# Moving the adjacency count-overflow test from VectorE scans of the fp8 codes to a ScalarE Relu with accumulator on the PSUM counts

A Trainium2 kernel in raw Bass, reviewed for correctness before it was run.

## The reference

~~~python
import numpy as np
import jax
import jax.numpy as jnp
def _softmax(x, axis=-1):
    return jax.nn.softmax(x, axis=axis)
def _gelu(x):
    return jax.nn.gelu(x, approximate=True)
def _silu(x):
    return jax.nn.silu(x)
def _sigmoid(x):
    return jax.nn.sigmoid(x)
def _layernorm(x, axis=-1, eps=1e-05):
    m = jnp.mean(x, axis=axis, keepdims=True)
    v = jnp.var(x, axis=axis, keepdims=True)
    return (x - m) / jnp.sqrt(v + eps)
def _scatter_add(tgt, idx, src, axis=0):
    return tgt.at[idx].add(src)
def _segment_sum(src, seg, n):
    return jax.ops.segment_sum(src, seg, n)
kernel_name = 'mk_gnn_resnorm_d2_gnn_r32_9b8321'
def setup_inputs(seed: int=0):
    np.random.seed(seed)
    _w = jnp.asarray
    def _rec_inputs():
        import jax
        import jax.numpy as jnp
        _gk = jax.random.key(seed)
        x = -0.0003713 + 1 * jax.random.normal(jax.random.fold_in(_gk, 1), (3125, 128), jnp.float32)
        _s = jax.random.randint(jax.random.fold_in(_gk, 2), (50000,), 0, 3125, jnp.int32)
        _d = jax.random.randint(jax.random.fold_in(_gk, 3), (50000,), 0, 3125, jnp.int32)
        _loop = jnp.arange(3125, dtype=jnp.int32)
        src = jnp.concatenate([_s, _d, _loop])
        dst = jnp.concatenate([_d, _s, _loop])
        _o = jnp.argsort(dst, stable=True)
        src = src[_o]
        dst = dst[_o]
        edge_type_8 = jax.random.randint(jax.random.fold_in(_gk, 13), (103125,), 0, 8, jnp.int32)
        edge_weight = jax.random.uniform(jax.random.fold_in(_gk, 14), (103125,), jnp.float32, 0.0, 1)
        return (x, src, dst, edge_type_8, edge_weight)
    x, src, dst, edge_type_8, edge_weight = _rec_inputs()
    def _L0_gnn_setup():
        import jax, jax.numpy as jnp
        import numpy as np
        N = 3125
        E = 50000
        D = 128
        L = 3
        OUT = 128
        key = jax.random.key(seed)
        ks = jax.random.split(key, 6)
        x = jax.random.normal(ks[0], (N, D), dtype=jnp.float32)
        edge_index = jax.random.randint(ks[1], (2, E), 0, N, dtype=jnp.int64)
        s = 1.0 / np.sqrt(D)
        conv_w = jax.random.normal(ks[2], (L, D, D), dtype=jnp.float32) * s
        conv_b = jax.random.normal(ks[3], (L, D), dtype=jnp.float32) * 0.01
        lin_w = jax.random.normal(ks[4], (OUT, D * (L + 1)), dtype=jnp.float32) * (1.0 / np.sqrt(D * (L + 1)))
        lin_b = jax.random.normal(ks[5], (OUT,), dtype=jnp.float32) * 0.01
        return {'x': x, 'edge_index': edge_index, 'conv_w': conv_w, 'conv_b': conv_b, 'lin_w': lin_w, 'lin_b': lin_b}
    _L0_gnn_all = _L0_gnn_setup()
    _L0_gnn_in = {k: v for k, v in _L0_gnn_all.items() if k in ('conv_w', 'conv_b', 'lin_w', 'lin_b')}
    del _L0_gnn_all
    def _L1_gnn_setup():
        import jax, jax.numpy as jnp
        import numpy as np
        N_NODES = 50000
        N_EDGES = 25000
        N_RELS = 8
        N_BASES = 4
        IN_FEAT = 128
        OUT_FEAT = 128
        key = jax.random.key(seed)
        k = jax.random.split(key, 7)
        x = jax.random.normal(k[0], (N_NODES, IN_FEAT), dtype=jnp.float32)
        edge_norm = jax.random.uniform(k[1], (N_EDGES,), dtype=jnp.float32)
        bases = jax.random.normal(k[2], (N_BASES, IN_FEAT, OUT_FEAT), dtype=jnp.float32) * 0.05
        w_comp = jax.random.normal(k[3], (N_RELS, N_BASES), dtype=jnp.float32)
        edge_src = jax.random.randint(k[4], (N_EDGES,), 0, N_NODES, dtype=jnp.int32)
        edge_dst = jax.random.randint(k[5], (N_EDGES,), 0, N_NODES, dtype=jnp.int32)
        edge_type = jax.random.randint(k[6], (N_EDGES,), 0, N_RELS, dtype=jnp.int32)
        return {'x': x, 'edge_norm': edge_norm, 'bases': bases, 'w_comp': w_comp, 'edge_src': edge_src, 'edge_dst': edge_dst, 'edge_type': edge_type}
    _L1_gnn_all = _L1_gnn_setup()
    _L1_gnn_in = {k: v for k, v in _L1_gnn_all.items() if k in ('bases', 'w_comp')}
    del _L1_gnn_all
    return {'x': x, 'src': src, 'dst': dst, 'edge_type_8': edge_type_8, 'edge_weight': edge_weight, 'L0_gnn_conv_w': _L0_gnn_in['conv_w'], 'L0_gnn_conv_b': _L0_gnn_in['conv_b'], 'L0_gnn_lin_w': _L0_gnn_in['lin_w'], 'L0_gnn_lin_b': _L0_gnn_in['lin_b'], 'L1_gnn_bases': _L1_gnn_in['bases'], 'L1_gnn_w_comp': _L1_gnn_in['w_comp']}
def reference(x, src, dst, edge_type_8, edge_weight, L0_gnn_conv_w, L0_gnn_conv_b, L0_gnn_lin_w, L0_gnn_lin_b, L1_gnn_bases, L1_gnn_w_comp):
    import jax
    import jax.numpy as jnp
    def _L0_gnn_ref(x, edge_index, conv_w, conv_b, lin_w, lin_b):
        import jax, jax.numpy as jnp
        import numpy as np
        N = 3125
        E = 50000
        D = 128
        L = 3
        OUT = 128
        n = x.shape[0]
        loop = jnp.arange(n, dtype=edge_index.dtype)
        src = jnp.concatenate([edge_index[0], loop])
        dst = jnp.concatenate([edge_index[1], loop])
        deg = jax.ops.segment_sum(jnp.ones_like(src, dtype=x.dtype), dst, num_segments=n)
        dinv = jnp.where(deg > 0, jax.lax.rsqrt(deg), 0.0)
        norm = (dinv[src] * dinv[dst])[:, None]
        def gcn_conv(h, W, b):
            hw = h @ W.T
            msg = hw[src] * norm
            agg = jax.ops.segment_sum(msg, dst, num_segments=n)
            return agg + b
        h_list = [x]
        for l in range(conv_w.shape[0]):
            h = jax.nn.elu(gcn_conv(h_list[l], conv_w[l], conv_b[l]))
            h = h + h_list[l]
            h_list.append(h)
        node_repr = jnp.concatenate(h_list, axis=1)
        return node_repr @ lin_w.T + lin_b
    def _L1_gnn_ref(x, edge_norm, bases, w_comp, edge_src, edge_dst, edge_type):
        import jax, jax.numpy as jnp
        import numpy as np
        N_NODES = 50000
        N_EDGES = 25000
        N_RELS = 8
        N_BASES = 4
        IN_FEAT = 128
        OUT_FEAT = 128
        N = x.shape[0]
        R = w_comp.shape[0]
        W = jnp.einsum('rb,bio->rio', w_comp, bases)
        msg = x[edge_src] * edge_norm[:, None]
        seg = edge_type * N + edge_dst
        agg = jax.ops.segment_sum(msg, seg, num_segments=R * N)
        agg = agg.reshape(R, N, -1)
        out = jnp.einsum('rni,rio->no', agg, W)
        return out
    edge_index = jnp.stack([src, dst])
    x = _layernorm(x + _L0_gnn_ref(x, edge_index, L0_gnn_conv_w, L0_gnn_conv_b, L0_gnn_lin_w, L0_gnn_lin_b), axis=-1)
    x = _layernorm(x + _L1_gnn_ref(x, edge_weight, L1_gnn_bases, L1_gnn_w_comp, src, dst, edge_type_8), axis=-1)
    return x
_drawn_inputs = setup_inputs
def setup_inputs(seed=0):
    import zlib
    import numpy as np
    out = dict(_drawn_inputs(seed))
    spreads = {}
    factors = {'L0_gnn_conv_b': 3.571, 'L0_gnn_lin_b': 3.657}
    for name, (base, spread) in spreads.items():
        noise = np.random.default_rng([zlib.crc32(name.encode()), seed]).standard_normal(out[name].shape)
        drawn = base * np.exp(spread * noise) if base else spread * noise
        out[name] = jnp.asarray(drawn.astype(out[name].dtype))
    for name, factor in factors.items():
        out[name] = (out[name] * factor).astype(out[name].dtype)
    return out
~~~

## The kernel before

This version passed the check below.

Parts that the change does not touch are left out, as marked.

~~~python
import concourse.bass as bass
from concourse import mybir
from contextlib import ExitStack
def build_program(nc, x, src, dst, etype, eweight, conv_w, conv_b, lin_w, lin_b, bases, w_comp, out):
    fp32, bf16 = mybir.dt.float32, mybir.dt.bfloat16
    i32, u32 = mybir.dt.int32, mybir.dt.uint32
    ALU = mybir.AluOpType
    ACT = mybir.ActivationFunctionType
    AX = mybir.AxisListType
    ds = bass.ds
    P = 128
    N, D = x.shape
    E = src.shape[0]
    LAYERS = conv_w.shape[0]
    RELS, NB = w_comp.shape
    BLK = 125
    NBLK = N // BLK
    ROWL = E // BLK
    TILES = -(-E // P)
    TPB = 33
    NCHK = -(-TILES // TPB)
    LTILES = TILES - TPB * (NCHK - 1)
    LNODES = N - P * (NCHK - 1)
    PADN = 4095
    assert N == NBLK * BLK and E == ROWL * BLK and 0 < LNODES <= P
    BW = 5
    QW = BW * NBLK
    WIN = 256
    WUSE = WIN - 1
    UB = 5
    NBUK = UB * P
    SSTEP = 165
    NSMP = E // SSTEP // BLK
    GRP = 4
    GN = GRP * BW
    NGRP = -(-(N // BW) // GRP)
    CH = 480
    GPC = CH // GN
    NCH = -(-N // CH)
    LASTG = NGRP - GPC * (NCH - 1)
    CW = [CH] * (NCH - 1) + [N - CH * (NCH - 1)]
    SW = [CH] * (NCH - 1) + [LASTG * GN]
    COFF = [CH * NBLK * c for c in range(NCH)]
    ADJ = COFF[-1] + NBLK * SW[-1]
    UBT = 4
    NUB = -(-NBLK // UBT)
    WN = 48
    WBACK = 21
    LO = [P * j // TPB - WBACK for j in range(TPB)]
    MAGIC = 12582912.0
    EPS = 1e-5
    BIG = 6 * P
    TURNS = [0] + [(GPC if c < NCH - 1 else LASTG) // GRP - 1 for c in range(1, NCH)]
    MOSTS = [sum(TURNS[0:c + 1]) for c in range(NCH)] + [sum(TURNS) + 1]
    TAILR = TILES - BIG
    LEFT = E - (TILES - 1) * P
    ctx = ExitStack()
    with ctx:
        def sb(name, shape, dt):
            return ctx.enter_context(nc.sbuf_tensor(name, shape, dt))
        def sem(name):
            return ctx.enter_context(nc.semaphore(name))
        arena = sb("arena", [P, ADJ], bf16)
        hT = sb("hT", [P, N], fp32)
        dinv_all = sb("dinv_all", [P, N], fp32)
        u = sb("u", [P, NBLK, 3, D], bf16)
# ... lines 67 to 71 left out
        ones = sb("ones", [P, P], bf16)
        onesf = sb("onesf", [P, 1], fp32)
        dinv_col = sb("dinv_col", [P, NBLK], fp32)
        thr_g = sb("thr_g", [P, UB], fp32)
        idx_s = sb("idx_s", [P, UB], u32)
        idx_w = sb("idx_w", [P, UB], u32)
        pos = sb("pos", [P, 3, UB], fp32)
        deg = sb("deg", [P, UB, BW], fp32)
        flag = sb("flag", [P, 1], i32)
        epst = sb("epst", [P, 1], fp32)
        compB = sb("compB", [P, RELS * NB], fp32)
        adj = arena[:, ADJ // 2:ADJ].bitcast(mybir.dt.float8e5)
        adj_codes = arena[:, ADJ // 2:ADJ].bitcast(mybir.dt.uint8)
        CODE8 = 0x48
        def carve(byte, cols, dt, size):
            return arena[:, byte // 2:(byte + cols * size) // 2].bitcast(dt)
        dstP = carve(0, ROWL, i32, 4)
        thr = carve(3300 + 28, NBUK, fp32, 4)
        cmp = arena[:, 3200:3200 + UB * NBUK].rearrange("p (k g) -> p k g", k=UB)
        samp = carve(12800, 32, fp32, 4)
        swin = carve(13056, UB * SSTEP, i32, 4).rearrange("p (b e) -> p b e", b=UB)
        swinf = carve(16384, UB * SSTEP, fp32, 4).rearrange("p (b e) -> p b e", b=UB)
        EW = UB * WIN
        dwin = carve(20480, EW, i32, 4).rearrange("p (b e) -> p b e", b=UB)
        ewin = carve(25600, EW, i32, 4).rearrange("p (b e) -> p b e", b=UB)
        dwf = carve(30720, EW, fp32, 4).rearrange("p (b e) -> p b e", b=UB)
# ... lines 98 to 100 left out
        RAW = 7 * P
# ... lines 102 to 106 left out
        dlT = carve(114048, TILES, fp32, 4)
        inT = carve(117376, TILES, fp32, 4)
        wst = carve(121600, LAYERS * D, fp32, 4).rearrange("p (l d) -> p l d", l=LAYERS)
        lst = carve(123392, (LAYERS + 1) * D, fp32, 4)
        iota_f = carve(126976, P, fp32, 4)
        xst = carve(COFF[-1] * 2, NBLK * D, fp32, 4).rearrange("p (s d) -> p s d", s=NBLK)
        SLOTS = 4
        uflat = arena[:, 50304 // 2:(50304 + 7168 + 16384) // 2]
        sT = [uflat[:, 1280 * a:1280 * (a + 1)] for a in range(2)]
        identb = arena[:, 47616 // 2:47616 // 2 + P]
        totals = carve(47872, 4, fp32, 4)
        flagf = carve(47904, 4, fp32, 4)
        most = sb("most", [P, 40], fp32)
        largest = sb("largest", [P, 1], fp32)
        OHC = 2 * P * GRP * 2
        hot = [[uflat[:, 3584 + OHC * (2 * s + a):3584 + OHC * (2 * s + a + 1)].rearrange("p (j v t) -> p j v t", v=P, t=2)
                for a in range(2)] for s in range(SLOTS // 2)]
        iota_v = uflat[:, 2560:2560 + 2 * P].rearrange("p (v t) -> p v t", t=2)
        RB = CH * NBLK * 2
        h_old = [carve(RB * l, N, fp32, 4) for l in range(LAYERS)]
        basesS = carve(12544, NB * D, fp32, 4).rearrange("p (b d) -> p b d", b=NB)
        srcI = carve(14592, TILES, u32, 4)
        dl = carve(17920, TILES, fp32, 4)
        wE = carve(RB + 12544, TILES, fp32, 4)
        tyE = carve(RB + 15872, TILES, fp32, 4)
        linbB = carve(RB + 19200, D, fp32, 4)
        coef = carve(3 * RB, TILES * NB, fp32, 4).rearrange("p (t b) -> p t b", b=NB)
        relw = carve(3 * RB + 13312, TILES, fp32, 4)
        xb = carve(4 * RB, NBLK * D, fp32, 4).rearrange("p (s d) -> p s d", s=NBLK)
        acc = carve(4 * RB + 12800, NB * P, fp32, 4)
        carry = carve(4 * RB + 14848, NB * P, fp32, 4)
# ... lines 138 to 148 left out
        MS = 3
# ... lines 150 to 171 left out
        table_d = nc.dram_tensor("table_scratch", [N, D], fp32, kind="Internal").ap()
        dinv_d = nc.dram_tensor("dinv_scratch", [NBUK * BW], fp32, kind="Internal").ap()
        edge_d = [nc.dram_tensor(f"edge_scratch{a}", [P, TILES], dt, kind="Internal").ap()
                  for a, dt in enumerate((fp32, u32, fp32, fp32, fp32))]
        h_d = [nc.dram_tensor(f"h_scratch{l}", [P, N], fp32, kind="Internal").ap() for l in range(LAYERS)]
        x1_d = nc.dram_tensor("x1_scratch", [N, D], fp32, kind="Internal").ap()
        ps = ctx.enter_context(nc.psum_tensor("ps", [P, 8, 512], fp32))
# ... lines 179 to 195 left out
        s_sq = sem("sqrt_ready")
        s_dinv = sem("dinv_ready")
        s_dinvd = sem("dinv_stored")
        s_dinvl = sem("dinv_columns_loaded")
        s_dinva = sem("dinv_rows_loaded")
        s_dl = sem("window_places_ready")
        s_edst = sem("edges_stored")
        s_tot = sem("totals_ready")
        s_totp = sem("totals_summed")
        s_hot = sem("onehots_ready")
        s_blk = sem("bucket_blocks_ready")
        s_adj = sem("adjacency_written")
        s_most = sem("largest_counts_known")
        s_w = sem("hw_ready")
        s_uf = sem("u_scaled")
        s_hi = sem("u_part0")
        s_r1 = sem("u_rest1")
        s_mid = sem("u_part1")
        s_u = sem("u_ready")
        s_agg = sem("aggregated")
        s_rd = sem("aggregate_read")
        s_exp = sem("exp_ready")
        s_h = sem("h_ready")
        s_hs = sem("h_stored")
        s_back = [sem(f"reloaded{r}") for r in range(6)]
# ... lines 221 to 270 left out
        GG = TPB // 3
        NJ = 2 + 8 + NCH + 6
# ... lines 273 to 280 left out
        GC = UBT * BLK
        GW = [min(N, GC * (c + 1)) - GC * c for c in range(NUB)]
        PASSES = 1 + LAYERS + NB
# ... lines 284 to 300 left out
        def general_pool(pool):
            pool.wait_ge(s_x1d, 16 * NUB)
            nc.gpsimd.iota(g_iota[:, :], pattern=[[1, N]], base=0, channel_multiplier=0, allow_small_or_imprecise_dtypes=True).then_inc(e_io, 1)
            nc.gpsimd.memset(g_rows[:, :], 1.0).then_inc(e_io, 1)
            nc.gpsimd.memset(g_zero[:, :], 0.0).then_inc(e_io, 1)
            nc.gpsimd.memset(g_nop[:, :], 0.0).then_inc(e_nop, 1)
            for p in range(1, PASSES):
                table = table_d if p <= LAYERS else x1_d
# ... lines 309 to 312 left out
                with pool.Fori(0, TILES) as t:
                    pool.wait_ge(e_idx, t + (TILES * (p - 1) + 1))
                    pool.wait_ge(e_nop, t + (TILES * (p - 1) + 1))
                    nc.gpsimd.tensor_tensor(g_nop[:, 0:1], epst[:, 0:1], epst[:, 0:1], ALU.add).then_inc(e_nop, 1)
                    nc.gpsimd.indirect_dma_start(out=g_rows[:, :], out_offset=None, in_=table,
                                                 in_offset=bass.IndirectOffsetOnAxis(ap=g_idx1[:, 0:1], axis=0)).then_inc(e_ga[p - 1], 16)
        def general_act(act):
            act.wait_ge(e_mm, TILES + 1)
            for c in range(NUB):
                ins = nc.scalar.activation(dinv_all[:, GC * c:GC * c + GW[c]], ps[:, c, 0:GW[c]], ACT.Sqrt, bias=onesf[:, 0:1])
                ins.then_inc(e_sq, 1)
            for l in range(LAYERS):
                for c in range(NUB):
                    act.wait_ge(e_min, NUB * l + c + 1)
                    nc.scalar.activation(work[:, 1, 0:GW[c]], work[:, 1, 0:GW[c]], ACT.Exp).then_inc(e_exp, 1)
            for r in range(2):
                act.wait_ge(e_var, r + 1)
                nc.scalar.activation(g_std[0:BLK, 0:NBLK], g_mv[0:BLK, :, 1], ACT.Sqrt, bias=epst[0:BLK, 0:1]).then_inc(e_std, 1)
        def general_dve(dve, link):
            V = nc.vector
# ... lines 333 to 342 left out
            def onehots(p):
                with dve.Fori(0, TILES) as t:
                    dve.wait_ge(e_mm, t + ((TILES + 1) * p + 1))
                    if p > 0:
                        V.tensor_copy(g_idx1[:, 0:1], g_src[:, ds(t, 1)]).then_inc(e_idx, 1)
                    if p <= LAYERS:
                        V.tensor_scalar(g_hot[:, :], g_iota[:, :], g_dst[:, ds(t, 1)], None, ALU.is_equal).then_inc(e_hot, 1)
# ... lines 350 to 410 left out
        def general_pe(pe):
            T = nc.tensor
# ... lines 413 to 467 left out
        def _(sp):
# ... lines 469 to 513 left out
            FULL = P * (NCHK - 1)
# ... lines 515 to 517 left out
            with sp.If(covered == 1):
# ... lines 519 to 521 left out
                with sp.Fori(0, NCHK - 1) as c:
                    sp.wait_ge(s_y, c + 1)
                    sp.dma_start(out_v[ds(c, 1), :, :].rearrange("s p d -> (s p) d"), ystage[:, 0, :]).then_inc(s_out, 16)
                sp.wait_ge(s_y, NCHK)
                sp.dma_start(out[FULL:N, :], ystage[0:LNODES, 0, :]).then_inc(s_out, 16)
# ... lines 527 to 529 left out
        @block.gpsimd
        def _(pool):
            for a in range(4):
                nc.gpsimd.memset(raws[a][:, 6, :], PADN if a == 0 else 0).then_inc(s_pad, 1)
            nc.gpsimd.iota(thr[:, :], pattern=[[BW, NBUK]], base=0, channel_multiplier=0, allow_small_or_imprecise_dtypes=True).then_inc(s_iota, 1)
            nc.gpsimd.iota(thr_g[:, :], pattern=[[BW * P, UB]], base=0, channel_multiplier=BW, allow_small_or_imprecise_dtypes=True).then_inc(s_iota, 1)
            nc.gpsimd.iota(iota_f[:, :], pattern=[[1, P]], base=0, channel_multiplier=-1, allow_small_or_imprecise_dtypes=True).then_inc(s_iota, 1)
            nc.gpsimd.iota(iota_v[:, :, :], pattern=[[1, P], [0, 2]], base=0, channel_multiplier=0, allow_small_or_imprecise_dtypes=True).then_inc(s_iota, 1)
            nc.gpsimd.iota(baseT[:, :], pattern=[[P, TILES]], base=0, channel_multiplier=0, allow_small_or_imprecise_dtypes=True).then_inc(s_iota, 1)
            nc.gpsimd.memset(ones[:, :], 1.0).then_inc(s_const, 1)
            nc.gpsimd.memset(onesf[:, :], 1.0).then_inc(s_const, 1)
            nc.gpsimd.memset(epst[:, :], EPS).then_inc(s_const, 1)
            nc.gpsimd.memset(dwin[:, :, WUSE:WIN], 0).then_inc(s_const, 1)
            nc.gpsimd.memset(ewin[:, :, WUSE:WIN], 0).then_inc(s_const, 1)
            edges_of = [a.rearrange("(n o) -> n o", o=1) for a in (dst, src)]
            pool.wait_ge(s_idxs, 1)
            for b in range(UB):
                nc.gpsimd.indirect_dma_start(out=swin[:, b, :], out_offset=None, in_=edges_of[0],
                                             in_offset=bass.IndirectOffsetOnAxis(ap=idx_s[:, b:b + 1], axis=0)).then_inc(s_swin, 16)
            pool.wait_ge(s_idxw, 1)
            for b in range(UB):
                for a, win in enumerate((dwin, ewin)):
                    nc.gpsimd.indirect_dma_start(out=win[:, b, 0:WUSE], out_offset=None, in_=edges_of[a],
                                                 in_offset=bass.IndirectOffsetOnAxis(ap=idx_w[:, b:b + 1], axis=0)).then_inc(s_bwin, 16)
            for t in range(NUB + 1):
                if t < NUB:
                    b0, nb = blocks_of(t)[0], len(blocks_of(t))
                    pool.wait_ge(s_hi, t + 1)
                    wk = work[0:BLK, t % 3, 0:nb * D].rearrange("p (s d) -> p s d", d=D)
                    nc.gpsimd.tensor_tensor(wk, wk, u[0:BLK, b0:b0 + nb, 0, :], ALU.subtract).then_inc(s_r1, 1)
                if t >= 1:
                    b0, nb = blocks_of(t - 1)[0], len(blocks_of(t - 1))
                    pool.wait_ge(s_mid, t)
                    wk = work[0:BLK, (t - 1) % 3, 0:nb * D].rearrange("p (s d) -> p s d", d=D)
                    nc.gpsimd.tensor_tensor(u[0:BLK, b0:b0 + nb, 2, :], wk, u[0:BLK, b0:b0 + nb, 1, :], ALU.subtract).then_inc(s_u, 1)
            pool.wait_ge(s_agg, NCH * (LAYERS - 1) + 5)
            nc.gpsimd.iota(iota_w[:, :], pattern=[[1, WN]], base=0, channel_multiplier=0, allow_small_or_imprecise_dtypes=True).then_inc(s_zero, 1)
            nc.gpsimd.memset(carry[:, :], 0.0).then_inc(s_zero, 1)
            pool.wait_ge(s_agg, NCH * (LAYERS - 1) + 6)
            nc.gpsimd.memset(zeros[:, :], 0.0).then_inc(s_zero, 1)
            pool.wait_ge(s_flag, 1)
            covered = pool.value_load(flag[0:1, 0:1], min_val=0, max_val=1)
            with pool.If(covered == 1):
                def gathers(c, first, count=TPB):
                    for g in range(-(-count // GG)):
# ... lines 575 to 578 left out
                        if not first or g:
                            pool.wait_ge(s_pch, c * 3 + g)
                        nc.gpsimd.tensor_tensor(fst[:, 12:13], epst[:, 0:1], epst[:, 0:1], ALU.add).then_inc(s_pch, 1)
                        for j in range(GG * g, min(count, GG * (g + 1))):
                            nc.gpsimd.indirect_dma_start(out=gat[:, j, :], out_offset=None, in_=x1_d,
# ... lines 584 to 591 left out
        def _(act):
            for a in range(3):
                act.wait_ge(s_raw[a], 48)
                nc.scalar.copy(rawf[a][:, 0:6, :], raws[a][:, 0:6, :]).then_inc(s_rawf, 1)
                nc.scalar.copy(rawf[a][0:TAILR, 6, :], raws[a][0:TAILR, 6, :]).then_inc(s_rawf, 1)
            n = 0
            def take(dest, rows, cols):
                nonlocal n
                act.wait_ge(s_job, n + 1)
                nc.scalar.copy(dest, ps[0:rows, n % 7, 0:cols]).then_inc(s_ev, 1)
                n += 1
            take(wT[:, :, :].rearrange("p l d -> p (l d)"), P, LAYERS * D)
# ... lines 604 to 607 left out
            for c in range(NCH):
                w = min(N, 500 * (c + 1)) - 500 * c
                take(hT[:, 500 * c:500 * c + w], P, w)
            act.wait_ge(s_deg, 1)
            nc.scalar.activation(deg[:, :, :], deg[:, :, :], ACT.Sqrt, bias=onesf[:, 0:1]).then_inc(s_sq, 1)
            for a in range(2):
                for q in range(3):
                    nb = min(2, UB - 2 * q)
                    o = sT[a].rearrange("p (b g h) -> p b h g", b=UB, h=2)[:, 2 * q:2 * q + nb, :, :]
                    act.wait_ge(s_job, n + 1)
                    for bb in range(nb):
                        ins = nc.scalar.copy(o[:, bb, :, :], ps[:, n % 7, 256 * bb:256 * bb + 256].rearrange("p (h g) -> p h g", h=2))
                        if bb == nb - 1:
                            ins.then_inc(s_ev, 1)
                        else:
                            ins.then_inc(s_ach, 1)
                    n += 1
            act.wait_ge(s_edst, 80)
            act.wait_ge(s_tot, 2)
            act.wait_ge(s_ev, NJ)
            def write_block(c, i, slot):
                region = adj[:, COFF[c]:COFF[c] + NBLK * SW[c]].rearrange("p (s n) -> p s n", s=NBLK)
                k = GPC * c + 2 * i + slot
                act.wait_ge(s_blk, k + 1)
                at = i * (2 * GN) + slot * GN
                nc.scalar.copy(region[:, :, at:at + GN], ps[:, 3 + k % SLOTS, 0:GN * NBLK].rearrange("p (n s) -> p s n", s=NBLK), saturate=False).then_inc(s_adj, 1)
            def parts(l, t):
                if t < NUB:
                    b0, nb = blocks_of(t)[0], len(blocks_of(t))
                    act.wait_ge(s_uf, NUB * l + t + 1)
                    nc.scalar.copy(u[0:BLK, b0:b0 + nb, 0, :], work[0:BLK, t % 3, 0:nb * D].rearrange("p (s d) -> p s d", d=D)).then_inc(s_hi, 1)
                if 0 < t <= NUB:
                    b0, nb = blocks_of(t - 1)[0], len(blocks_of(t - 1))
                    act.wait_ge(s_r1, NUB * l + t)
                    nc.scalar.copy(u[0:BLK, b0:b0 + nb, 1, :], work[0:BLK, (t - 1) % 3, 0:nb * D].rearrange("p (s d) -> p s d", d=D)).then_inc(s_mid, 1)
            def exps(l, c):
                act.wait_ge(s_rd, 2 * NCH * l + 2 * c + 2)
                nc.scalar.activation(work[:, 1, 0:CW[c]], work[:, 1, 0:CW[c]], ACT.Exp).then_inc(s_exp, 1)
            for i in range(GPC // 2):
# ... lines 647 to 666 left out
            for j in range(NUB):
                b0, nb = blocks_of(j)[0], len(blocks_of(j))
                act.wait_ge(s_var, j + 1)
                nc.scalar.activation(rstd[0:BLK, b0:b0 + nb], mv[0:BLK, b0:b0 + nb, 1], ACT.Sqrt, bias=epst[0:BLK, 0:1]).then_inc(s_std, 1)
            act.wait_ge(s_flag, 1)
            covered = act.value_load(flag[0:1, 0:1], min_val=0, max_val=1)
            with act.If(covered == 1):
                act.wait_ge(s_zero, 3)
                nc.scalar.copy(ps[:, 4, 0:WN], iota_w[:, :]).then_inc(s_iw, 1)
                with act.Fori(0, NCHK) as c:
                    act.wait_ge(s_fv, c + 1)
                    nc.scalar.activation(fst[:, 8:9], fst[:, 7:8], ACT.Sqrt, bias=epst[:, 0:1]).then_inc(s_fs, 1)
            with act.Else():
                general_act(act)
        @block.vector
        def _(dve):
# ... lines 683 to 693 left out
            V = nc.vector
# ... lines 695 to 709 left out
            link(V.tensor_copy(swinf[:, :, :], swin[:, :, :]))
            for b in range(UB):
                link(V.tensor_scalar(junk[:, 0:SSTEP], swinf[:, b, :], thr_g[:, b:b + 1], None, ALU.is_lt, ALU.add, accum_out=pos[:, 1, b:b + 1]))
            link(V.tensor_tensor(pos[:, 2, :], pos[:, 0, :], pos[:, 1, :], ALU.add))
            link(V.tensor_scalar(pos[:, 2, :], pos[:, 2, :], float(E - WUSE), None, ALU.min))
            V.tensor_copy(idx_w[:, :], pos[:, 2, :]).then_inc(s_idxw, 1)
            dve.wait_ge(s_ev, 10)
            link(V.tensor_tensor(dlT[:, :], edgeT[0][:, :], baseT[:, :], ALU.subtract))
            link(V.memset(totals[:, :], 0.0))
            link(V.tensor_scalar(inT[:, :], dlT[:, :], 0.0, None, ALU.is_ge))
            V.scalar_tensor_tensor(baseT[:, :], dlT[:, :], float(WN), inT[:, :], ALU.is_lt, ALU.mult,
                                   accum_out=totals[:, 1:2]).then_inc(s_dl, 1)
            dve.wait_ge(s_const, 5)
            dve.wait_ge(s_bwin, 32 * UB)
            link(V.tensor_copy(swf[:, :, :], ewin[:, :, :]))
            link(V.tensor_copy(dwf[:, :, :], dwin[:, :, :]))
            link(V.tensor_scalar(hif[:, :, :], swf[:, :, :], 0.5, 1.0 / BLK, ALU.add, ALU.mult))
            link(V.tensor_scalar(hif[:, :, :], hif[:, :, :], -0.5, MAGIC, ALU.add, ALU.add))
            link(V.tensor_scalar(hif[:, :, :], hif[:, :, :], MAGIC, None, ALU.subtract))
            V.scalar_tensor_tensor(swf[:, :, :], hif[:, :, :], float(-BLK), swf[:, :, :], ALU.mult, ALU.add).then_inc(s_win, 1)
            for b in range(UB):
                link(V.tensor_scalar(dwf[:, b, :], dwf[:, b, :], thr_g[:, b:b + 1], None, ALU.subtract))
            link(V.memset(dwf[:, :, WUSE:WIN], -1.0))
            V.scalar_tensor_tensor(hif[:, :, :], dwf[:, :, :], float(NBLK), hif[:, :, :], ALU.mult, ALU.add).then_inc(s_win, 1)
            for b in range(UB):
                for k in range(BW):
                    link(V.tensor_scalar(junk[:, 0:WIN], dwf[:, b, :], float(k), None, ALU.is_equal, ALU.add, accum_out=deg[:, b, k:k + 1]))
            link(V.memset(totals[:, 2:4], 0.0))
            V.tensor_reduce(totals[:, 0:1], deg[:, :, :], AX.XY, ALU.add).then_inc(s_tot, 1)
            dve.wait_ge(s_tot, 1)
            V.memset(flagf[:, :], 0.0).then_inc(s_deg, 1)
            dve.wait_ge(s_sq, 1)
            V.reciprocal(deg[:, :, :], deg[:, :, :]).then_inc(s_dinv, 1)
            dve.wait_ge(s_ev, NJ)
            dve.wait_ge(s_win, 2)
            V.tensor_copy(flagf[:, 0:1], totals[:, 0:1]).then_inc(s_tot, 1)
            BANK0 = [0, 1, 2, 7, 0, 1, 2]
            def onehots(k, pair, first, groups=2):
                if not first:
                    dve.wait_ge(s_blk, k - (SLOTS - 2))
                for a in range(2):
                    w = (P, QW)[a]
                    codes = sT[a][:, ds(k * 8, 8 * groups)].rearrange("p (j t) -> p j t", t=2)
                    V.tensor_tensor(hot[pair][a][:, 0:GRP * groups, 0:w, :], iota_v[:, None, 0:w, :].broadcast_to([P, GRP * groups, w, 2]),
                                    codes[:, :, None, :].broadcast_to([P, GRP * groups, w, 2]), ALU.is_equal).then_inc(s_hot, 1)
            def scaled(l, t):
                b0, nb = blocks_of(t)[0], len(blocks_of(t))
# ... lines 757 to 761 left out
                V.tensor_tensor(wk, ps[0:BLK, bank, 0:nb * D].rearrange("p (s d) -> p s d", d=D),
                                dinv_col[0:BLK, b0:b0 + nb, None].broadcast_to([BLK, nb, D]), ALU.mult).then_inc(s_uf, 1)
            def parts(l):
                for t in range(NUB + 2):
# ... lines 766 to 780 left out
            def post(l, c):
# ... lines 782 to 785 left out
                dve.wait_ge(s_agg, NCH * l + c + 1)
                V.tensor_tensor(z, ps[:, agg_bank(l, c), 0:w], dinv_all[:, at:at + w], ALU.mult).then_inc(s_rd, 1)
                dve.wait_ge(s_rd, 2 * NCH * l + 2 * c + 1)
                V.tensor_scalar(m, z, b, 0.0, ALU.add, ALU.min).then_inc(s_rd, 1)
# ... lines 790 to 798 left out
                    dve.wait_ge(s_dinvl, 16)
                if 1 <= i <= NUB:
                    scaled(0, i - 1)
            dve.wait_ge(s_u, NUB)
            for c in range(1, NCH):
                for pair in range(2):
                    onehots(GPC * c + 2 * pair, pair, False)
                if c == 2:
                    dve.wait_ge(s_hs, 16)
                    dve.wait_ge(s_dinva, 16)
                if c >= 2:
                    post(0, c - 2)
                turns = TURNS[c]
                piece = NBLK * CH // turns
                with dve.Fori(1, turns + 1) as i:
                    for pair in range(2):
                        onehots(i * SLOTS + (GPC * c + 2 * pair), pair, False)
                    dve.wait_ge(s_adj, GPC * c)
                    V.tensor_reduce(most[:, ds(i + (MOSTS[c - 1] - 1), 1)], adj_codes[:, ds(i * piece + (COFF[c - 1] - piece), piece)],
                                    AX.X, ALU.max).then_inc(s_most, 1)
            onehots(NGRP - 1, 0, False, groups=1)
            for c in (NCH - 2, NCH - 1):
                post(0, c)
            parts(1)
            dve.wait_ge(s_hs, 32)
            for c in range(NCH):
                if c == 0:
                    V.tensor_reduce(most[:, MOSTS[NCH - 1]:MOSTS[NCH - 1] + 1], adj_codes[:, COFF[NCH - 1]:ADJ], AX.X, ALU.max).then_inc(s_most, 1)
                post(1, c)
            L = LAYERS - 1
            parts(L)
            dve.wait_ge(s_hs, 16 * LAYERS)
            def relation(r):
                link(V.scalar_tensor_tensor(relw[:, :], tyE[:, :], float(r), wE[:, :], ALU.is_equal, ALU.mult))
                for b in range(NB):
                    s = compB[:, r * NB + b:r * NB + b + 1]
                    if r == 0:
                        link(V.tensor_scalar(coef[:, :, b], relw[:, :], s, None, ALU.mult))
                    else:
                        link(V.scalar_tensor_tensor(coef[:, :, b], relw[:, :], s, coef[:, :, b], ALU.mult, ALU.add))
            done = 0
            for c in range(NCH):
                if c == NCH - 1:
                    dve.wait_ge(s_back[4], 16)
                    link(V.tensor_tensor(xb[0:BLK], xb[0:BLK], linbB[0:BLK, None, :].broadcast_to([BLK, NBLK, D]), ALU.add))
                post(L, c)
                if c == 1:
                    dve.wait_ge(s_back[1], 64)
                for _ in range((0, 2, 2, 2, 1, 1, 0)[c]):
                    relation(done)
                    done += 1
            dve.wait_ge(s_most, MOSTS[-1])
            link(V.tensor_reduce(largest[:, :], most[:, 0:MOSTS[-1]], AX.X, ALU.max))
            V.tensor_scalar(totals[:, 2:3], largest[:, :], float(CODE8), float(E) / P, ALU.is_lt, ALU.mult).then_inc(s_tot, 1)
            dve.wait_ge(s_totp, 1)
            link(V.tensor_scalar(flagf[0:1, 0:3], ps[0:1, 7, 0:3], float(E), None, ALU.is_equal))
            link(V.tensor_tensor(flagf[0:1, 0:1], flagf[0:1, 0:1], flagf[0:1, 1:2], ALU.mult))
            link(V.tensor_tensor(flagf[0:1, 0:1], flagf[0:1, 0:1], flagf[0:1, 2:3], ALU.mult))
            V.tensor_copy(flag[0:1, 0:1], flagf[0:1, 0:1]).then_inc(s_flag, 1)
            for t in range(NUB + 1):
                if t < NUB:
                    b0, nb = blocks_of(t)[0], len(blocks_of(t))
                    dve.wait_ge(s_lin, t + 1)
                    y = xb[0:BLK, b0:b0 + nb, :]
                    link(V.tensor_tensor(y, ps[0:BLK, 5 + t % 3, 0:nb * D].rearrange("p (s d) -> p s d", d=D), y, ALU.add))
                    for q in range(nb):
                        link(V.bn_stats(bnst[0:BLK, q, 0:6], xb[0:BLK, b0 + q, :]))
                    for q in range(nb):
                        ins = V.bn_aggr(mv[0:BLK, b0 + q, :], bnst[0:BLK, q, 0:6])
                        ins.then_inc(s_var, 1) if q == nb - 1 else link(ins)
                    dve.wait_ge(s_var, t + 1)
                if t > 0:
# ... lines 871 to 873 left out
                    for q in range(b0, b0 + nb):
                        ins = V.tensor_scalar(xb[0:BLK, q, :], xb[0:BLK, q, :], mv[0:BLK, q, 0:1], rstd[0:BLK, q:q + 1], ALU.subtract, ALU.mult)
                        ins.then_inc(s_x1, 1) if q == b0 + nb - 1 else link(ins)
            dve.wait_ge(s_x1, NUB)
            dve.wait_ge(s_back[0], 64)
# ... lines 879 to 881 left out
            with dve.If(covered == 1):
                def indices(c, g, count=TPB):
                    w = min(count, GG * (g + 1)) - GG * g
                    V.tensor_copy(idxg[:, GG * g:GG * g + w], srcI[:, ds(c * TPB + GG * g, w)]).then_inc(s_idx, 1)
                for g in range(3):
                    indices(0, g)
                dve.wait_ge(s_iw, 1)
                dve.wait_ge(s_x1r, 32)
                def moving(c, j, first):
                    if not first:
                        dve.wait_ge(s_mu, c * TPB + (j - MS + 1))
                    V.scalar_tensor_tensor(mov[:, j % MS, :, :], ps[:, 4:5, 0:WN].broadcast_to([P, NB, WN]),
                                           dl[:, ds(c * TPB + j, 1)],
                                           coef[:, ds(c * TPB + j, 1), :].rearrange("p t b -> p (t b)")[:, :, None].broadcast_to([P, NB, WN]),
                                           ALU.is_equal, ALU.mult).then_inc(s_m, 1)
                def fold(c, count=TPB):
                    dve.wait_ge(s_mu, c * TPB + count)
# ... lines 899 to 908 left out
                def norm(c, first):
                    dve.wait_ge(s_fs, c + 1)
                    link(V.reciprocal(fst[:, 9:10], fst[:, 8:9]))
                    if not first:
                        dve.wait_ge(s_out, c * 16)
                    V.tensor_scalar(ystage[:, 0, :], ystage[:, 1, :], fst[:, 6:7], fst[:, 9:10], ALU.subtract, ALU.mult).then_inc(s_y, 1)
                    dve.wait_ge(s_y, c + 1)
                def chunk(c, head, second=False, count=TPB, following=TPB):
                    at_stats, at_norm = (17, 21) if count == TPB else (11, 13)
                    for j in range(count):
# ... lines 919 to 935 left out
                chunk(NCHK - 2, False, following=LTILES)
                chunk(NCHK - 1, False, count=LTILES, following=0)
                fold(NCHK - 1, LTILES)
                V.tensor_copy(aggf[:, :, :].rearrange("p b n -> p (b n)"), acc[:, :]).then_inc(s_af, 1)
                stats(NCHK - 1)
                norm(NCHK - 1, False)
            with dve.Else():
                chain[0] = before
                general_dve(dve, link)
        @block.tensor
        def _(pe):
            T = nc.tensor
            pe.wait_ge(s_const, 5)
            pe.wait_ge(s_cmp, NSMP)
            for b in range(UB):
                for k in range(NSMP):
                    last = T.matmul(ps[:, 7, b:b + 1], cmp[0:BLK, k, P * b:P * (b + 1)], ones[0:BLK, 0:1], start=(k == 0), stop=(k == NSMP - 1))
            last.then_inc(s_cnt, 1)
            n = 0
            def job(parts):
                nonlocal n
                if n >= 7:
                    pe.wait_ge(s_ev, n - 6)
                for o0, o1, src_ap, rows in parts:
                    last = T.transpose(ps[0:src_ap.shape[1], n % 7, o0:o1], src_ap, ident[0:rows, 0:rows])
# ... lines 961 to 981 left out
            pe.wait_ge(s_ev, NJ)
            pe.wait_ge(s_tot, 2)
            BANK0 = [0, 1, 2, 7, 0, 1, 2]
            def products(l, j):
# ... lines 986 to 990 left out
            def build(k, slot, first, c=None, q0=0, count=0):
                pe.wait_ge(s_hot, k // 2 * 2 + 2)
                if not first:
                    pe.wait_ge(s_adj, k - (SLOTS - 1))
                done = 0
                for at in range(2 * GRP):
# ... lines 997 to 1001 left out
                    while done < count * (at + 1) // (2 * GRP):
                        one_row(0, c, q0 + done // 3, done % 3, first=(q0 == 0))
                        done += 1
            def one_row(l, c, s, k, first=False, end=False):
                region = adj[0:BLK, COFF[c]:COFF[c] + NBLK * SW[c]].rearrange("p (s n) -> p s n", s=NBLK)
                return T.matmul(ps[:, agg_bank(l, c), 0:CW[c]], u[0:BLK, s, k, :], region[:, s, 0:CW[c]],
                                start=(first and s == 0 and k == 0), stop=(end and k == 2))
            def rows(l, c, s, first=False, end=False):
                for k in range(3):
                    last = one_row(l, c, s, k, first, end)
# ... lines 1012 to 1029 left out
            for c in range(1, NCH):
# ... lines 1031 to 1034 left out
                if c == 1:
                    pe.wait_ge(s_u, NUB)
                pe.wait_ge(s_adj, GPC * c)
                if c - 1 >= 3:
                    pe.wait_ge(s_rd, 2 * (c - 1 - 3) + 1)
# ... lines 1040 to 1047 left out
                rows(0, c - 1, NBLK - 1, end=True).then_inc(s_agg, 1)
            pe.wait_ge(s_adj, NGRP)
            pe.wait_ge(s_rd, 2 * (NCH - 1 - 3) + 1)
            for s in range(NBLK - 1):
# ... lines 1052 to 1054 left out
            for l in range(1, LAYERS):
# ... lines 1056 to 1060 left out
                for c in range(NCH):
# ... lines 1062 to 1070 left out
                    rows(l, c, NBLK - 1, end=True).then_inc(s_agg, 1)
            pe.wait_ge(s_tot, 3)
            pe.wait_ge(s_dl, 1)
            T.matmul(ps[0:1, 7, 0:3], onesf[:, 0:1], totals[:, 0:3], start=True, stop=True).then_inc(s_totp, 1)
            pe.wait_ge(s_flag, 1)
            for r in range(3):
# ... lines 1077 to 1089 left out
            with pe.If(covered == 1):
                pe.wait_ge(s_zero, 3)
                pe.wait_ge(s_x1, NUB)
                NPREV = sum(1 for j in range(TPB) if LO[j] < 0)
# ... lines 1094 to 1126 left out
_INS = ['x', 'src', 'dst', 'edge_type_8', 'edge_weight', 'L0_gnn_conv_w', 'L0_gnn_conv_b', 'L0_gnn_lin_w',
        'L0_gnn_lin_b', 'L1_gnn_bases', 'L1_gnn_w_comp']
_OUTS = [((3125, 128), 'float32')]
def kernel(**inputs):
# ... lines 1131 to 1136 left out
    for name in _INS:
        a = _np.ascontiguousarray(inputs[name])
        arrays[f"in_{name}_dram"] = a
        args.append(nc.dram_tensor(f"in_{name}_dram", a.shape, _mybir.dt.from_np(a.dtype), kind="ExternalInput").ap())
    for i, (shape, dtype) in enumerate(_OUTS):
        dt = _mybir.dt.from_np(_np.dtype(dtype))
        args.append(nc.dram_tensor(f"out_{i}_dram", shape, dt, kind="ExternalOutput").ap())
# ... lines 1144 to 1148 left out
~~~

## The change

The fast path is only taken if every edge multiplicity is at most 7, so that it fits the fp8 adjacency exactly. Previously VectorE re-read the whole fp8 adjacency as bytes and took maxima. Now ScalarE, after copying each block of counts out of PSUM, runs Relu(count - 7) over the same bank and stores the row sum in one column of `over`. VectorE reduces the 157 columns once, and a zero maximum sets the third validity total.

~~~diff
--- before.py
+++ after.py
@@ -49,10 +49,8 @@
     LO = [P * j // TPB - WBACK for j in range(TPB)]
     MAGIC = 12582912.0
     EPS = 1e-5
     BIG = 6 * P
-    TURNS = [0] + [(GPC if c < NCH - 1 else LASTG) // GRP - 1 for c in range(1, NCH)]
-    MOSTS = [sum(TURNS[0:c + 1]) for c in range(NCH)] + [sum(TURNS) + 1]
     TAILR = TILES - BIG
     LEFT = E - (TILES - 1) * P
     ctx = ExitStack()
     with ctx:
@@ -80,10 +78,8 @@
         flag = sb("flag", [P, 1], i32)
         epst = sb("epst", [P, 1], fp32)
         compB = sb("compB", [P, RELS * NB], fp32)
         adj = arena[:, ADJ // 2:ADJ].bitcast(mybir.dt.float8e5)
-        adj_codes = arena[:, ADJ // 2:ADJ].bitcast(mybir.dt.uint8)
-        CODE8 = 0x48
         def carve(byte, cols, dt, size):
             return arena[:, byte // 2:(byte + cols * size) // 2].bitcast(dt)
         dstP = carve(0, ROWL, i32, 4)
         thr = carve(3300 + 28, NBUK, fp32, 4)
@@ -115,14 +111,15 @@
         sT = [uflat[:, 1280 * a:1280 * (a + 1)] for a in range(2)]
         identb = arena[:, 47616 // 2:47616 // 2 + P]
         totals = carve(47872, 4, fp32, 4)
         flagf = carve(47904, 4, fp32, 4)
-        most = sb("most", [P, 40], fp32)
-        largest = sb("largest", [P, 1], fp32)
+        excess = sb("excess", [P, 1], fp32)
+        minus7 = sb("minus7", [P, 1], fp32)
         OHC = 2 * P * GRP * 2
         hot = [[uflat[:, 3584 + OHC * (2 * s + a):3584 + OHC * (2 * s + a + 1)].rearrange("p (j v t) -> p j v t", v=P, t=2)
                 for a in range(2)] for s in range(SLOTS // 2)]
         iota_v = uflat[:, 2560:2560 + 2 * P].rearrange("p (v t) -> p v t", t=2)
+        over = uflat[:, 2560 + 2 * P:2560 + 2 * P + 2 * NGRP].bitcast(fp32)
         RB = CH * NBLK * 2
         h_old = [carve(RB * l, N, fp32, 4) for l in range(LAYERS)]
         basesS = carve(12544, NB * D, fp32, 4).rearrange("p (b d) -> p b d", b=NB)
         srcI = carve(14592, TILES, u32, 4)
@@ -204,9 +201,8 @@
         s_totp = sem("totals_summed")
         s_hot = sem("onehots_ready")
         s_blk = sem("bucket_blocks_ready")
         s_adj = sem("adjacency_written")
-        s_most = sem("largest_counts_known")
         s_w = sem("hw_ready")
         s_uf = sem("u_scaled")
         s_hi = sem("u_part0")
         s_r1 = sem("u_rest1")
@@ -538,8 +534,9 @@
             nc.gpsimd.iota(baseT[:, :], pattern=[[P, TILES]], base=0, channel_multiplier=0, allow_small_or_imprecise_dtypes=True).then_inc(s_iota, 1)
             nc.gpsimd.memset(ones[:, :], 1.0).then_inc(s_const, 1)
             nc.gpsimd.memset(onesf[:, :], 1.0).then_inc(s_const, 1)
             nc.gpsimd.memset(epst[:, :], EPS).then_inc(s_const, 1)
+            nc.gpsimd.memset(minus7[:, :], -7.0).then_inc(s_const, 1)
             nc.gpsimd.memset(dwin[:, :, WUSE:WIN], 0).then_inc(s_const, 1)
             nc.gpsimd.memset(ewin[:, :, WUSE:WIN], 0).then_inc(s_const, 1)
             edges_of = [a.rearrange("(n o) -> n o", o=1) for a in (dst, src)]
             pool.wait_ge(s_idxs, 1)
@@ -623,15 +620,18 @@
                             ins.then_inc(s_ach, 1)
                     n += 1
             act.wait_ge(s_edst, 80)
             act.wait_ge(s_tot, 2)
+            act.wait_ge(s_const, 6)
             act.wait_ge(s_ev, NJ)
             def write_block(c, i, slot):
                 region = adj[:, COFF[c]:COFF[c] + NBLK * SW[c]].rearrange("p (s n) -> p s n", s=NBLK)
                 k = GPC * c + 2 * i + slot
                 act.wait_ge(s_blk, k + 1)
                 at = i * (2 * GN) + slot * GN
-                nc.scalar.copy(region[:, :, at:at + GN], ps[:, 3 + k % SLOTS, 0:GN * NBLK].rearrange("p (n s) -> p s n", s=NBLK), saturate=False).then_inc(s_adj, 1)
+                nc.scalar.copy(region[:, :, at:at + GN], ps[:, 3 + k % SLOTS, 0:GN * NBLK].rearrange("p (n s) -> p s n", s=NBLK), saturate=False).then_inc(s_ach, 1)
+                counts = ps[:, 3 + k % SLOTS, 0:GN * NBLK]
+                nc.scalar.activation(counts, counts, ACT.Relu, bias=minus7[:, 0:1], accum_out=over[:, k:k + 1]).then_inc(s_adj, 1)
             def parts(l, t):
                 if t < NUB:
                     b0, nb = blocks_of(t)[0], len(blocks_of(t))
                     act.wait_ge(s_uf, NUB * l + t + 1)
@@ -718,9 +718,9 @@
             link(V.memset(totals[:, :], 0.0))
             link(V.tensor_scalar(inT[:, :], dlT[:, :], 0.0, None, ALU.is_ge))
             V.scalar_tensor_tensor(baseT[:, :], dlT[:, :], float(WN), inT[:, :], ALU.is_lt, ALU.mult,
                                    accum_out=totals[:, 1:2]).then_inc(s_dl, 1)
-            dve.wait_ge(s_const, 5)
+            dve.wait_ge(s_const, 6)
             dve.wait_ge(s_bwin, 32 * UB)
             link(V.tensor_copy(swf[:, :, :], ewin[:, :, :]))
             link(V.tensor_copy(dwf[:, :, :], dwin[:, :, :]))
             link(V.tensor_scalar(hif[:, :, :], swf[:, :, :], 0.5, 1.0 / BLK, ALU.add, ALU.mult))
@@ -807,24 +807,19 @@
                     dve.wait_ge(s_hs, 16)
                     dve.wait_ge(s_dinva, 16)
                 if c >= 2:
                     post(0, c - 2)
-                turns = TURNS[c]
-                piece = NBLK * CH // turns
-                with dve.Fori(1, turns + 1) as i:
+                with dve.Fori(1, (GPC if c < NCH - 1 else LASTG) // SLOTS) as i:
                     for pair in range(2):
                         onehots(i * SLOTS + (GPC * c + 2 * pair), pair, False)
-                    dve.wait_ge(s_adj, GPC * c)
-                    V.tensor_reduce(most[:, ds(i + (MOSTS[c - 1] - 1), 1)], adj_codes[:, ds(i * piece + (COFF[c - 1] - piece), piece)],
-                                    AX.X, ALU.max).then_inc(s_most, 1)
             onehots(NGRP - 1, 0, False, groups=1)
             for c in (NCH - 2, NCH - 1):
                 post(0, c)
             parts(1)
+            dve.wait_ge(s_adj, NGRP)
+            link(V.tensor_reduce(excess[:, :], over[:, :], AX.X, ALU.max))
             dve.wait_ge(s_hs, 32)
             for c in range(NCH):
-                if c == 0:
-                    V.tensor_reduce(most[:, MOSTS[NCH - 1]:MOSTS[NCH - 1] + 1], adj_codes[:, COFF[NCH - 1]:ADJ], AX.X, ALU.max).then_inc(s_most, 1)
                 post(1, c)
             L = LAYERS - 1
             parts(L)
             dve.wait_ge(s_hs, 16 * LAYERS)
@@ -846,11 +841,9 @@
                     dve.wait_ge(s_back[1], 64)
                 for _ in range((0, 2, 2, 2, 1, 1, 0)[c]):
                     relation(done)
                     done += 1
-            dve.wait_ge(s_most, MOSTS[-1])
-            link(V.tensor_reduce(largest[:, :], most[:, 0:MOSTS[-1]], AX.X, ALU.max))
-            V.tensor_scalar(totals[:, 2:3], largest[:, :], float(CODE8), float(E) / P, ALU.is_lt, ALU.mult).then_inc(s_tot, 1)
+            V.tensor_scalar(totals[:, 2:3], excess[:, :], 0.0, float(E) / P, ALU.is_equal, ALU.mult).then_inc(s_tot, 1)
             dve.wait_ge(s_totp, 1)
             link(V.tensor_scalar(flagf[0:1, 0:3], ps[0:1, 7, 0:3], float(E), None, ALU.is_equal))
             link(V.tensor_tensor(flagf[0:1, 0:1], flagf[0:1, 0:1], flagf[0:1, 1:2], ALU.mult))
             link(V.tensor_tensor(flagf[0:1, 0:1], flagf[0:1, 0:1], flagf[0:1, 2:3], ALU.mult))
@@ -944,9 +937,9 @@
                 general_dve(dve, link)
         @block.tensor
         def _(pe):
             T = nc.tensor
-            pe.wait_ge(s_const, 5)
+            pe.wait_ge(s_const, 6)
             pe.wait_ge(s_cmp, NSMP)
             for b in range(UB):
                 for k in range(NSMP):
                     last = T.matmul(ps[:, 7, b:b + 1], cmp[0:BLK, k, P * b:P * (b + 1)], ones[0:BLK, 0:1], start=(k == 0), stop=(k == NSMP - 1))
~~~

## The check

The check is the build for the chip, then a run in the instruction-level simulator with its race detector on. The run must end, and the outputs must be finite and agree with the reference within bounds. The ways it can end:

A. it passes
B. a data race: two accesses to the same memory (SBUF, PSUM or DRAM) that nothing orders, a PSUM bank conflict among them
C. a semaphore race: a wait that different increments can meet, or an increment or clear that is not ordered with a wait and can change what the wait sees
D. deadlock or hang: instructions wait on each other for ever, whether the build finds the cycle, the simulator stops, or the run times out
E. NaN or inf turns up in an output or on the way
F. wrong values: finite, but they differ from the reference by more than the check allows
G. a read of memory that was never written or still holds another tile's data, or an access out of bounds
H. the build refuses the kernel: no space, an operand or instruction that the hardware rules do not allow, or a check of the builder such as low-precision accumulation
I. the chip stops the program with an error

## The review, before the run

Sizes: N=3125, E=103125, GRP=4, GN=20, NGRP=157, GPC=24, NCH=7, LASTG=13, SLOTS=4.

**`over` placement.** `uflat` starts at arena byte 50304 and holds 11776 bf16 elements. `sT` takes 0..2560, `iota_v` 2560..2816, `over` 2816..3130, and `hot` starts at 3584. `over` therefore sits in a gap at bytes 55936..56564, 4-byte aligned, and its 314 bf16 become 157 fp32.

Its one visible overlap is `h_old[2]` at 48000..60500. That buffer holds the layer-1 result, which `post(1, c)` produces. The linked reduce of `over` comes earlier in VectorE order, so the reload cannot overtake it. Earlier scratch there would be finished by `s_edst` 80, `s_tot` 2 and `s_ev` NJ, which ScalarE awaits before its first block.

**Initialisation of `over`.** `write_block` runs once for each k in 0..156, and each call writes `over[:, k:k+1]`. The last call is c=6, i=6, slot 0, so k=156. All 157 columns are written before `dve.wait_ge(s_adj, NGRP)` passes. The 500 PSUM columns per block are the ones the copy already read, on 128 partitions.

**PSUM banks 3..6.** PE writes block k, ScalarE waits `s_blk`, copies, then runs Relu in place. `s_adj` has moved to the Relu. PE reuses the bank after `pe.wait_ge(s_adj, k - (SLOTS - 1))`, which means block k-4 has finished both ScalarE instructions. Layer-0 products and aggregation use banks 0, 1, 2 and 7. Later layers follow `pe.wait_ge(s_adj, NGRP)`. ScalarE writes do not alter the written-bits, and the banks already held stale counts when reused, so the next block starts as before.

**Copy result read by PE.** The copy now increments `s_ach`, while PE waits on `s_adj` from the following Relu. This relies on in-order ScalarE completion. The visible `sT` copies already rely on it: one of each pair signals `s_ach`, and VectorE waits only on `s_ev`.

**Least trusted place.** In `write_block` the Relu writes `counts`, which the preceding copy reads, with no self-wait on `s_ach`. This is a write after a read on one engine. ScalarE is a strict FIFO and the copy's operand stream precedes the Relu's writes, so the hardware order holds. There is no read-after-write between the two: the Relu reads PE's data, not the copy's output. A detector that demands a semaphore for every same-engine overlap would object. Pool's self-waits on `s_pch` and `e_nop` show care about write-after-write, which is a different case.

**`s_const`.** There are now six increments, with `minus7` fourth. VectorE, PE and ScalarE wait for the full 6. Visible consumers of `dwin` and `ewin` were moved from 5 to 6. ScalarE waits before its first use of `minus7`.

**VectorE loop.** `Fori(1, 24 // 4)` gives 5 trips and `Fori(1, 13 // 4)` gives 2, matching the old `TURNS`. The dropped `s_adj` wait protected only the code scan. Reuse of `hot` is guarded by `dve.wait_ge(s_blk, k - (SLOTS - 2))`, which covers groups k-4 and k-3 of that pair.

**Deadlock.** `dve.wait_ge(s_adj, NGRP)` follows `parts(1)`, which already needs the finished layer-0 aggregation and so all 157 blocks. `s_tot` still receives three increments. No visible use of `s_most` remains.

**Numerics.** Counts are exact fp32 integers. Relu(c-7) sums to zero exactly when every c is at most 7, the same condition as code < 0x48 in e5m2. E/P = 805.6640625 is exact, so the partition sum equals 103125. A false alarm would only select the general path.

**Build rules.** The PSUM output is fp32, the bias is a [P,1] fp32 pointer and the accumulator goes to fp32 SBUF. The two new SBUF columns are smaller than the removed `most` and `largest`.

Chances: A 0.68, B 0.15, C 0.02, D 0.03, E 0.02, F 0.03, G 0.04, H 0.02, I 0.01.

Forecast: A.

## The result

The version failed with a data race.

~~~text
RaceCondition: Single-core race (core 0)
WRITE(ps) without proper synchronization with prior op READ(ps) which is Activation instruction #35, but this WRITE is only synchronized with Activation instructions through #34.
Prior Instruction I-764 : ACT TensorCopy wait:S[bucket_blocks_ready]>=1 out=[dt.float8e5@arena_set+78500:[[157000, 128], [480, 25], [1, 20]]] in=[dt.float32@ps_set+1536:[[4096, 128], [1, 25], [25, 20]]]  update:S[act_chain]++1
Current Instruction I-765 : ACT Activation out=[dt.float32@ps_set+1536:[[4096, 128], [1, 500]], dt.float32@arena_set+13984:[[39250, 128], [1, 1]]] in=[dt.float32@ps_set+1536:[[4096, 128], [1, 500]], dt.float32@minus7_set:[[1, 128], [1, 1]], 1, 0] func=ActivationFunctionType.Relu  update:S[adjacency_written]++1
~~~

## The repair

A later version passed the same check. Against the failing version:

~~~diff
--- before.py
+++ after.py
@@ -113,18 +113,19 @@
         totals = carve(47872, 4, fp32, 4)
         flagf = carve(47904, 4, fp32, 4)
         excess = sb("excess", [P, 1], fp32)
         minus7 = sb("minus7", [P, 1], fp32)
         OHC = 2 * P * GRP * 2
         hot = [[uflat[:, 3584 + OHC * (2 * s + a):3584 + OHC * (2 * s + a + 1)].rearrange("p (j v t) -> p j v t", v=P, t=2)
                 for a in range(2)] for s in range(SLOTS // 2)]
         iota_v = uflat[:, 2560:2560 + 2 * P].rearrange("p (v t) -> p v t", t=2)
         over = uflat[:, 2560 + 2 * P:2560 + 2 * P + 2 * NGRP].bitcast(fp32)
+        above = [arena[:, 74000 // 2 + 500 * s:74000 // 2 + 500 * (s + 1)] for s in range(SLOTS)]
         RB = CH * NBLK * 2
         h_old = [carve(RB * l, N, fp32, 4) for l in range(LAYERS)]
         basesS = carve(12544, NB * D, fp32, 4).rearrange("p (b d) -> p b d", b=NB)
         srcI = carve(14592, TILES, u32, 4)
         dl = carve(17920, TILES, fp32, 4)
         wE = carve(RB + 12544, TILES, fp32, 4)
         tyE = carve(RB + 15872, TILES, fp32, 4)
         linbB = carve(RB + 19200, D, fp32, 4)
         coef = carve(3 * RB, TILES * NB, fp32, 4).rearrange("p (t b) -> p t b", b=NB)
@@ -624,19 +625,19 @@
             act.wait_ge(s_const, 6)
             act.wait_ge(s_ev, NJ)
             def write_block(c, i, slot):
                 region = adj[:, COFF[c]:COFF[c] + NBLK * SW[c]].rearrange("p (s n) -> p s n", s=NBLK)
                 k = GPC * c + 2 * i + slot
                 act.wait_ge(s_blk, k + 1)
                 at = i * (2 * GN) + slot * GN
                 nc.scalar.copy(region[:, :, at:at + GN], ps[:, 3 + k % SLOTS, 0:GN * NBLK].rearrange("p (n s) -> p s n", s=NBLK), saturate=False).then_inc(s_ach, 1)
                 counts = ps[:, 3 + k % SLOTS, 0:GN * NBLK]
-                nc.scalar.activation(counts, counts, ACT.Relu, bias=minus7[:, 0:1], accum_out=over[:, k:k + 1]).then_inc(s_adj, 1)
+                nc.scalar.activation(above[k % SLOTS], counts, ACT.Relu, bias=minus7[:, 0:1], accum_out=over[:, k:k + 1]).then_inc(s_adj, 1)
             def parts(l, t):
                 if t < NUB:
                     b0, nb = blocks_of(t)[0], len(blocks_of(t))
                     act.wait_ge(s_uf, NUB * l + t + 1)
                     nc.scalar.copy(u[0:BLK, b0:b0 + nb, 0, :], work[0:BLK, t % 3, 0:nb * D].rearrange("p (s d) -> p s d", d=D)).then_inc(s_hi, 1)
                 if 0 < t <= NUB:
                     b0, nb = blocks_of(t - 1)[0], len(blocks_of(t - 1))
                     act.wait_ge(s_r1, NUB * l + t)
                     nc.scalar.copy(u[0:BLK, b0:b0 + nb, 1, :], work[0:BLK, (t - 1) % 3, 0:nb * D].rearrange("p (s d) -> p s d", d=D)).then_inc(s_mid, 1)
~~~

## Which parts matter

Each of these was run through the same check:

- only the part of the repair at lines 122 to 122 (from `RB = CH * NBLK * 2`) of the failing version: failed with a data race, as before

## Why

**The fault.** `write_block` issues two ScalarE instructions on the same PSUM columns.

The first is the copy. It reads `ps[:, 3 + k % SLOTS, 0:GN * NBLK]` and writes the fp8 adjacency. The second is the new `nc.scalar.activation(counts, counts, ACT.Relu, ...)`. It names those 500 columns as both input and output. Its write therefore follows the copy's read of the same bytes. Nothing between the two makes ScalarE wait for the copy to complete. The copy signals `s_ach`, but `write_block` never waits on that semaphore.

**How the message arises.** Both operands start at `ps_set+1536`, which is 3 × 512 and so bank 3. The copy waits for `bucket_blocks_ready` >= 1, so k = 0. The accumulator address `arena_set+13984` in fp32 units is byte 55936, the first column of `over`. The report is thus about the first call of `write_block`.

The Activation line carries no wait. The last visible wait on a ScalarE signal before the pair is `act.wait_ge(s_ev, NJ)`. Before it, the visible code and NJ give:
- 6 raw copies
- 23 `s_ev` jobs (2 + 8 + 7 + 6)
- 4 extra `s_ach` copies
- 1 square root

That is 34 instructions, if each job is one ScalarE instruction and the omitted lines add none. It matches "through #34", with the copy as #35. In this report the detector did not accept queue order for a later write after an earlier read on one engine; it asked for a wait that covers the read.

**What the repair does.** The operative line sends the Relu's output to `above[k % SLOTS]` in SBUF. Both ScalarE instructions now only read the bank, so the conflicting write is gone. This cures the fault rather than hiding it. The elementwise result was never needed. Only `over[:, k:k + 1]` is used, and no visible line reads `above`.

The new definition places four 1000-byte slots at bytes 74000 to 78000, below the fp8 matrix at byte 78500. `coef`, from byte 72000, takes those bytes later, after VectorE's `dve.wait_ge(s_adj, NGRP)`. It is needed for the name to exist but cures nothing alone. The run with only that part failed with the same race.

Rotating the four slots also orders their reuse. Block k writes the slot of block k-4. ScalarE first waits for `s_blk`. PE built block k only after `pe.wait_ge(s_adj, k - (SLOTS - 1))`, which includes the Relu of block k-4.

The bf16 output should not round the test. The Trainium skill, "ScalarE activation tables: per-element evaluation and per-set limits", says the accumulator adds the fp32 results.

**What has nothing to do with it.** `minus7`, the sixth `s_const`, the place of `over`, the shorter VectorE loop and the final reduce all stand unchanged in the passing version. So does the move of `s_adj` to the second instruction. PE's wait on the Relu is accepted as covering the earlier copy.

**Not settled.** A wait on `s_ach` before an in-place Relu should also order the pair, with ScalarE idle until the copy ends (not run). The tool stopped at its first report, so the failing version's final values are unknown.

## On a chip

Harm on a chip is not shown: the PSUM page makes ScalarE's queue strict FIFO, and the Relu's writes come after its own reads, so the copy probably reads first. The ScalarE page does say that back-to-back ACTIVATEs overlap by about 93 ns, and no page measures a write after a read between two of them. If a write did overtake, the adjacency would take max(count - 7, 0) in place of a count and give wrong values without an error.

## The review in hindsight

The review found the exact pair and named it the least trusted place, but gave B only 0.15 and forecast A.

The step that went wrong is "ScalarE is a strict FIFO and the copy's operand stream precedes the Relu's writes, so the hardware order holds." It answered whether the hardware is likely to be safe. The check asks whether a wait orders the two accesses. The later thought, that a strict detector "would object", was the right one and was left open.

The `sT` copies were rightly cited for PE's wait on the Relu: they show that another engine's wait on a later ScalarE signal covers an earlier instruction. Those copies touch different columns, so they say nothing about one ScalarE instruction overwriting another's input.

The self-waits on `s_pch` and `e_nop` were set aside as "a different case". They do concern writes after writes on Pool, but they were a sign that this code does not lean on queue order there. VectorE points the same way. In `relation`, every read of `relw` is wrapped in `link`, whose body is not printed, before the next call overwrites it. No visible ScalarE pair had relied on queue order for such an overlap. With no closing line of code for the suspicion, B should have led.

The placement of `over`, the counts of `s_const`, the loop trips and the exactness of the test were right, and all of them stand in the passing version.

## What to carry to other kernels

When a second instruction is added on an engine that already reads a buffer, check whether it writes that buffer, in place included. The race detector counted a write after a read on one engine as a race without a wait on completion, even with the two instructions adjacent. If only the accumulator output is wanted, the elementwise result can go to scratch instead; then check which wait orders each reuse of that scratch and every other use of its bytes. A later signal covering earlier work for another engine does not by itself order two instructions on the same engine, unless a wait leads back to that engine.
